# A change to a kernel

A Trainium2 kernel in Tile for eight cores. Each change is traced through the code before it is run; then its result is given, and at the end why.

## The inputs

From the reference program:

~~~python
kernel_name = 'mk_adj_resnorm_d4_adj_r2_b4bfcc'
~~~

The reference program's inputs, by name, type and shape, before any split over the cores:

~~~text
x: bfloat16 [128, 128, 128]
adj: bfloat16 [128, 128]
L0_gnn_Wg0: bfloat16 [128, 128]
L0_gnn_bg0: bfloat16 [128]
L0_gnn_Wg1: bfloat16 [128, 128]
L0_gnn_bg1: bfloat16 [128]
L0_gnn_Wih: bfloat16 [4, 512, 128]
L0_gnn_Whh: bfloat16 [4, 512, 128]
L0_gnn_bih: bfloat16 [4, 512]
L0_gnn_bhh: bfloat16 [4, 512]
L1_gnn_W: bfloat16 [128, 384]
L2_gnn_W1: bfloat16 [256, 128]
L2_gnn_b1: bfloat16 [256]
L2_gnn_g1: bfloat16 [256]
L2_gnn_be1: bfloat16 [256]
L2_gnn_W2: bfloat16 [128, 256]
L2_gnn_b2: bfloat16 [128]
L2_gnn_g2: bfloat16 [128]
L2_gnn_be2: bfloat16 [128]
L3_gnn_W: bfloat16 [3, 128, 128]
L3_gnn_bias: bfloat16 [128]
~~~

## The kernel

This version passes the check below.

~~~python
from contextlib import ExitStack
from concourse import mybir
from concourse.libnrt import CoreAddress
from concourse.replica_groups import get_dma_mask_from_physical, logical_to_physical_core_id
bf = mybir.dt.bfloat16
f32 = mybir.dt.float32
A = mybir.ActivationFunctionType
O = mybir.AluOpType
X = mybir.AxisListType.X
GROUPS = [list(range(8))]
EPS = 1e-5
NEG = -1e30
def input_shard_spec():
    return {"x": (("core_a", "core_b", "hbm"), None, None)}
def kernel(tc, ins, outs):
    nc = tc.nc
    ins = {k: v[tuple(slice(None) for _ in v.shape)] for k, v in ins.items()}
    V, S, G, T = nc.vector, nc.scalar, nc.gpsimd, nc.tensor
    pid = nc.partition_id()
    class Late:
        def __init__(self, eng):
            self.eng, self.anchor = eng, None
        def __getattr__(self, name):
            def call(*a, **k):
                i = getattr(self.eng, name)(*a, **k)
                if self.anchor is not None:
                    info = mybir.DependencyInfo(mybir.DependencyClass.NoSync, mybir.DependencyReason.DATA)
                    tc.add_manual_dep(i.ins, self.anchor.ins.name, info, reason="prefer the critical path")
                return i
            return call
    LV, LG = Late(nc.vector), Late(nc.gpsimd)
    with (
        ExitStack() as stack,
        tc.sbuf_pool(name="const", bufs=1) as cp,
        tc.sbuf_pool(name="work", bufs=2) as wp,
        tc.sbuf_pool(name="lp", bufs=1) as lp,
        tc.psum_pool(name="pg", bufs=4) as pgp,
        tc.psum_pool(name="pl", bufs=1) as plp,
    ):
        def pgt(dt=f32, n=512):
            return pgp.tile([128, n], dt, name="pg", tag="pg")
        def plt(k, dt=f32, n=512):
            return plp.tile([128, n], dt, name=f"pl{k}", tag=f"pl{k}")
        turn = [0]
        def pla(dt=f32, n=512):
            turn[0] += 1
            return plt(turn[0] % 4, dt, n)
        def misc(dt=f32, n=512):
            turn[0] += 1
            return pgt(dt, n) if turn[0] % 2 else plt(turn[0] // 2 % 4, dt, n)
        adj = cp.tile([128, 128], bf, name="adj")
        nc.sync.dma_start(out=adj[:], in_=ins["adj"])
        x = cp.tile([128, 16, 128], bf, name="x")
        def load_x(eng, q):
            eng.dma_start(
                out=x[:, 4 * q : 4 * q + 4, :], in_=ins["x"][4 * q : 4 * q + 4].rearrange("b t d -> t b d")
            )
        load_x(nc.sync, 0)
        S.preload_act_table(A.Exp)
        wg = cp.tile([128, 2, 128], bf, name="wg")
        bg = cp.tile([128, 2, 128], bf, name="bg")
        V.memset(bg[:], 0.0)
        nc.scalar.dma_start(out=wg[:, 0, :], in_=ins["L0_gnn_Wg0"])
        nc.scalar.dma_start(out=bg[0:1, 0, :], in_=ins["L0_gnn_bg0"].unsqueeze(0))
        nc.scalar.dma_start(out=wg[:, 1, :], in_=ins["L0_gnn_Wg1"])
        nc.scalar.dma_start(out=bg[0:1, 1, :], in_=ins["L0_gnn_bg1"].unsqueeze(0))
        wih_d = ins["L0_gnn_Wih"].rearrange("p r h -> (p r) h")
        whh_d = ins["L0_gnn_Whh"].rearrange("p r h -> (p r) h")
        wi1 = cp.tile([128, 4, 128], bf, name="wi1")
        nc.sync.dma_start(out=wi1[:], in_=wih_d[0:512, :].rearrange("(u k) h -> u k h", k=4))
        load_x(nc.sync, 1)
        wih = cp.tile([128, 12, 128], bf, name="wih")
        whh = cp.tile([128, 12, 128], bf, name="whh")
        nc.sync.dma_start(out=wih[:], in_=wih_d[512:2048, :].rearrange("(u k) h -> u k h", k=12))
        load_x(nc.sync, 2)
        nc.sync.dma_start(out=whh[:], in_=whh_d[512:2048, :].rearrange("(u k) h -> u k h", k=12))
        load_x(nc.sync, 3)
        wqkv = cp.tile([128, 384], bf, name="wqkv")
        nc.sync.dma_start(out=wqkv[:], in_=ins["L1_gnn_W"])
        w1 = cp.tile([128, 2, 128], bf, name="w1")
        nc.sync.dma_start(out=w1[:], in_=ins["L2_gnn_W1"].rearrange("(a c) d -> c a d", c=128))
        w2 = cp.tile([128, 256], bf, name="w2")
        nc.sync.dma_start(out=w2[:], in_=ins["L2_gnn_W2"])
        w3 = cp.tile([128, 3, 128], bf, name="w3")
        nc.sync.dma_start(out=w3[:], in_=ins["L3_gnn_W"].rearrange("k f o -> f k o"))
        bnp = cp.tile([6, 128], bf, name="bnp")
        nc.sync.dma_start(out=bnp[0:2, :], in_=ins["L2_gnn_g1"].rearrange("(a c) -> a c", c=128))
        nc.sync.dma_start(out=bnp[2:4, :], in_=ins["L2_gnn_be1"].rearrange("(a c) -> a c", c=128))
        nc.sync.dma_start(out=bnp[4:5, :], in_=ins["L2_gnn_g2"].unsqueeze(0))
        nc.sync.dma_start(out=bnp[5:6, :], in_=ins["L2_gnn_be2"].unsqueeze(0))
        b3 = cp.tile([1, 128], bf, name="b3")
        nc.sync.dma_start(out=b3[:], in_=ins["L3_gnn_bias"].unsqueeze(0))
        ident = cp.tile([128, 128], bf, name="ident")
        G.memset(ident[:], 0.0)
        G.affine_select(out=ident[:], in_=ident[:], compare_op=O.not_equal, fill=1.0, base=0, pattern=[[-1, 128]], channel_multiplier=1)
        onec = cp.tile([128, 1], bf, name="onec")
        V.memset(onec[:], 1.0)
        nhalf = cp.tile([128, 16], f32, name="nhalf")
        V.memset(nhalf[:], -0.5)
        bl = cp.tile([8, 4, 128], bf, name="bl")
        G.dma_start(out=bl[0:4, :, :], in_=ins["L0_gnn_bih"].rearrange("p (g u) -> g p u", u=128))
        G.dma_start(out=bl[4:8, :, :], in_=ins["L0_gnn_bhh"].rearrange("p (g u) -> g p u", u=128))
        ind = cp.tile([128, 4], bf, name="ind")
        V.memset(ind[:], 0.0)
        for half, bases in ((slice(0, 2), (1, 5)), (slice(2, 4), (0, 4))):
            for base in bases:
                G.affine_select(out=ind[:, half], in_=ind[:, half], compare_op=O.not_equal, fill=1.0, base=base, pattern=[[2, 2]], channel_multiplier=-1)
        GATE = [1, 3, 0, 2]
        adjT = cp.tile([128, 128], bf, name="adjT")
        pt = pgt(bf, 1024)
        T.transpose(pt[:, 0:128], adj[:], ident[:])
        V.tensor_copy(adjT[:], pt[:, 0:128])
        rs = cp.tile([128, 128], bf, name="rs")
        V.memset(rs[:], 0.0)
        pr = pgt()
        T.matmul(pr[0:1, 0:128], onec[:], adjT[:], start=True, stop=True)
        V.tensor_copy(rs[0:1, :], pr[0:1, 0:128])
        def rep4(ap):
            return ap.unsqueeze(1).to_broadcast([128, 4, 128])
        def v4(ap):
            return ap.rearrange("p (a b) -> p a b", b=128)
        hT = [cp.tile([128, 4, 128], bf, name=f"hT{k}") for k in range(4)]
        xm = cp.tile([128, 16], f32, name="xm")
        xc = cp.tile([128, 16, 128], bf, name="xc")
        def gcn(q):
            ks = slice(4 * q, 4 * q + 4)
            p0 = pgt()
            for b in range(4):
                T.matmul(p0[:, b * 128 : (b + 1) * 128], x[:, 4 * q + b, :], adjT[:], start=(b == 0), stop=(b == 3))
            a0 = wp.tile([128, 512], bf, name="a0")
            V.tensor_copy(a0[:], p0[:])
            V.tensor_reduce(xm[:, ks], x[:, ks, :], X, O.add)
            G.tensor_scalar(xm[:, ks], xm[:, ks], -1.0 / 128, None, O.mult)
            G.tensor_tensor(xc[:, ks, :], x[:, ks, :], xm[:, ks].unsqueeze(2).to_broadcast([128, 4, 128]), O.add)
            yield
            p1 = pgt()
            T.matmul(v4(p1[:]), rs[:], rep4(bg[:, 0, :]), start=True, stop=False)
            for b in range(4):
                T.matmul(p1[:, b * 128 : (b + 1) * 128], a0[:, b * 128 : (b + 1) * 128], wg[:, 0, :], start=False, stop=(b == 3))
            h1 = wp.tile([128, 512], bf, name="h1")
            S.activation(h1[:], p1[:], A.Relu)
            yield
            p2 = pgt()
            for b in range(4):
                T.matmul(p2[:, b * 128 : (b + 1) * 128], h1[:, b * 128 : (b + 1) * 128], adjT[:], start=(b == 0), stop=(b == 3))
            a1 = wp.tile([128, 512], bf, name="a1")
            V.tensor_copy(a1[:], p2[:])
            yield
            p3 = pgt()
            T.matmul(v4(p3[:]), bg[:, 1, :], rep4(rs[:]), start=True, stop=False)
            T.matmul(p3[:], wg[:, 1, :], a1[:], start=False, stop=True)
            S.activation(hT[q][:].rearrange("p a b -> p (a b)"), p3[:], A.Relu)
            yield
        wi1T = cp.tile([128, 4, 128], bf, name="wi1T")
        wihT = cp.tile([128, 12, 128], bf, name="wihT")
        whhT = cp.tile([128, 12, 128], bf, name="whhT")
        def prep1():
            V.tensor_scalar(blg[0:8, :, :], bl[:], gsc[:], None, O.mult)
            p = pgt(bf, 1024)
            for k in range(4):
                T.transpose(p[:, k * 128 : (k + 1) * 128], wi1[:, k, :], ident[:])
            S.copy(wi1T[:].rearrange("p a b -> p (a b)").rearrange("p (u k) -> p k u", k=4), p[:, 0:512].rearrange("p (a b) -> p a b", b=128))
            V.tensor_scalar(wi1T[:, 2, :], wi1T[:, 2, :], 2.0, None, O.mult)
        blg = cp.tile([128, 4, 128], bf, name="blg")
        V.memset(blg[:], 0.0)
        gsc = cp.tile([8, 1], f32, name="gsc")
        V.memset(gsc[:], 1.0)
        for base in (-2, -6):
            G.affine_select(out=gsc[:], in_=gsc[:], compare_op=O.not_equal, fill=2.0, base=base, pattern=[[0, 1]], channel_multiplier=1)
        def prep2():
            for dst, src in ((wihT, wih), (whhT, whh)):
                dv = dst[:].rearrange("p a b -> p (a b)").rearrange("p (u k) -> p k u", k=12)
                for k0 in (0, 8):
                    n = min(8, 12 - k0)
                    p = pgt(bf, 1024)
                    for j in range(n):
                        T.transpose(p[:, j * 128 : (j + 1) * 128], src[:, k0 + j, :], ident[:])
                    (S.copy if dst is wihT else V.tensor_copy)(dv[:, k0 : k0 + n, :], p[:, : n * 128].rearrange("p (a b) -> p a b", b=128))
                V.tensor_scalar(dst[:, 2::4, :], dst[:, 2::4, :], 2.0, None, O.mult)
        def ltile(n, name):
            return lp.tile([128, n], bf, name=name, tag=name)
        class Step:
            def __init__(self, q, p, s, prev):
                self.q, self.p, self.s, self.prev = q, p, s, prev
                self.nw = 128 // p
                self.n = 4 * self.nw
                self.xin = hT[q][:, :, s : s + p * (self.nw - 1) + 1 : p]
                order = list(range(0 if s else 1, 4))
                per = 512 // self.n
                self.groups = [order[j : j + per] for j in range(0, len(order), per)]
            def x(self):
                n, p, s = self.n, self.p, self.s
                self.ps = []
                for j, slots in enumerate(self.groups):
                    ps = plt(self.q) if j == 0 else pgt()
                    self.ps.append(ps)
                    k0, m = slots[0], len(slots)
                    T.matmul(ps[:, : m * n].rearrange("p (m n) -> p m n", n=n), blg[:, p - 1, :], ind[:, k0 : k0 + m].unsqueeze(2).to_broadcast([128, m, n]), start=True, stop=False, skip_group_check=True)
                    for k, sl in enumerate(slots):
                        w = wi1T[:, GATE[sl], :] if p == 1 else wihT[:, (p - 2) * 4 + GATE[sl], :]
                        o = ps[:, k * n : k * n + n].rearrange("p (a b) -> p a b", b=self.nw)
                        T.matmul(o, w, self.xin, start=False, stop=(s == 0), skip_group_check=True)
            def h(self):
                q, n, p, s = self.q, self.n, self.p, self.s
                self.gt = wp.tile([128, 4 * n], bf, name=f"gt{q}", tag=f"gt{q}")
                for ps, slots in zip(self.ps, self.groups):
                    k0, m = slots[0], len(slots)
                    if s:
                        for k, sl in enumerate(slots):
                            T.matmul(ps[:, k * n : k * n + n], whhT[:, (p - 2) * 4 + GATE[sl], :], self.prev.hs[:, :n], start=False, stop=True, skip_group_check=True)
                    S.activation(self.gt[:, k0 * n : (k0 + m) * n], ps[:, : m * n], A.Tanh, scale=0.5)
            def gate(self, k):
                return self.gt[:, k * self.n : (k + 1) * self.n]
            def sig(self):
                sg = self.gt[:, (0 if self.s else self.n) : 3 * self.n]
                V.tensor_scalar(sg, sg, 0.5, 0.5, O.mult, O.add)
            def products(self):
                q, n = self.q, self.n
                self.cc = wp.tile([128, n], bf, name=f"C{q}", tag=f"C{q}")
                if self.s == 0:
                    V.tensor_tensor(self.cc[:], self.gate(2), self.gate(3), O.mult)
                    return
                self.u = lp.tile([128, n], bf, name=f"u{q}", tag=f"u{q}")
                self.w = lp.tile([128, n], bf, name=f"w{q}", tag=f"w{q}")
                V.tensor_tensor(self.u[:], self.gate(0), self.prev.cc[:], O.mult)
                V.tensor_tensor(self.w[:], self.gate(2), self.gate(3), O.mult)
            def c(self):
                if self.s:
                    V.tensor_tensor(self.cc[:], self.u[:], self.w[:], O.add)
            def tanh(self):
                q, n = self.q, self.n
                self.tc = wp.tile([128, n], bf, name=f"tc{q}", tag=f"tc{q}")
                S.activation(self.tc[:], self.cc[:], A.Tanh)
            def o(self):
                q, n = self.q, self.n
                if self.s < self.p - 1:
                    self.hs = wp.tile([128, n], bf, name=f"hs{q}", tag=f"hs{q}")
                    V.tensor_tensor(self.hs[:], self.gate(1), self.tc[:], O.mult)
                else:
                    win = lambda a: a.rearrange("p (a b) -> p a b", b=self.nw)
                    V.tensor_tensor(self.xin, win(self.gate(1)), win(self.tc[:]), O.mult)
        cen = cp.tile([128, 128], bf, name="cen")
        mask = cp.tile([128, 128], bf, name="mask")
        maskT = cp.tile([128, 128], bf, name="maskT")
        sel = cp.tile([128, 4, 128], bf, name="sel")
        nm = [cp.tile([128, 128], bf, name=f"nm{k}") for k in range(2)]
        vaug = [cp.tile([128, 4, 4, 33], bf, name=f"vaug{k}") for k in range(4)]
        def prep_attn():
            G.tensor_scalar(cen[:], ident[:], -1.0 / 128, None, O.add)
            yield
            for m, a in ((mask, adj), (maskT, adjT)):
                G.tensor_scalar(m[:], a[:], 0.0, NEG, O.is_equal, O.mult)
                yield
            sel4 = cp.tile([128, 4], bf, name="sel4")
            G.memset(sel4[:], 0.0)
            yield
            for h in range(4):
                G.affine_select(out=sel4[:], in_=sel4[:], compare_op=O.not_equal, fill=1.0, base=-32 * h, pattern=[[-1, 4]], channel_multiplier=1)
                yield
            G.tensor_copy(sel[:], sel4[:].unsqueeze(2).to_broadcast([128, 4, 128]))
            yield
            for k in range(2):
                G.memset(nm[k][:], 0.0)
                yield
            for k in range(4):
                G.memset(vaug[k][:].rearrange("p a b c -> p (a b) c")[:, :, 32:33], 1.0)
                yield
        epst = cp.tile([128, 1], f32, name="epst")
        V.memset(epst[:], EPS)
        def rsqrt(var, n, scale, name):
            ln = wp.tile([128, n], f32, name="ln", tag="ln" + name)
            S.activation(ln[:], var, A.Ln, bias=epst[:], scale=scale)
            rstd = wp.tile([128, n], f32, name="rstd", tag="rstd" + name)
            S.activation(rstd[:], ln[:], A.Exp, scale=-0.5)
            return rstd
        def rstd_of_centered(src4, name):
            ms = wp.tile([128, 4, 2], f32, name="ms", tag="ms" + name)
            st = wp.tile([128, 2, 6], f32, name="st", tag="st" + name)
            for b in (1, 3):
                V.bn_stats(st[:, b // 2, :], src4[:, b, :])
            for b in (1, 3):
                V.bn_aggr(ms[:, b, :], st[:, b // 2, :])
            for b in (0, 2):
                junk = wp.tile([128, 128], bf, name="junk", tag="junk" + name)
                S.activation(junk[:], src4[:, b, :], A.Square, scale=128.0**-0.5, accum_out=ms[:, b, 1:2])
            return rsqrt(ms[:, :, 1], 4, 1.0, name)
        def ln_stats(src4, name):
            st = wp.tile([128, 4, 6], f32, name="st", tag="st" + name)
            mv = wp.tile([128, 4, 2], f32, name="mv", tag="mv" + name)
            for b in range(4):
                V.bn_stats(st[:, b, :], src4[:, b, :])
            for b in range(4):
                V.bn_aggr(mv[:, b, :], st[:, b, :])
            return mv, rsqrt(mv[:, :, 1], 4, 1.0, name)
        x2 = cp.tile([128, 16, 128], bf, name="x2")
        aT = cp.tile([128, 16, 128], bf, name="aT")
        st1 = cp.tile([128, 2, 4, 6], f32, name="st1")
        def attn(q):
            P, Q = misc, lambda k, *a: misc(*a)
            qs = slice(4 * q, 4 * q + 4)
            py = Q(0)
            T.matmul(v4(py[:]), ident[:], xc[:, qs, :], start=True, stop=False)
            for b in range(4):
                T.matmul(py[:, b * 128 : (b + 1) * 128], hT[q][:, b, :], cen[:], start=False, stop=(b == 3))
            py4 = v4(py[:])
            rstd = rstd_of_centered(py4, "1")
            yield
            x1 = wp.tile([128, 4, 128], bf, name="x1", tag=f"x1_{q}")
            V.tensor_tensor(x1[:], py4, rstd[:].unsqueeze(2).to_broadcast([128, 4, 128]), O.mult)
            yield
            px = Q(1, bf, 1024)
            for b in range(4):
                T.transpose(px[:, b * 128 : (b + 1) * 128], x1[:, b, :], ident[:])
            x1T = wp.tile([128, 512], bf, name="x1T")
            S.copy(x1T[:], px[:, 0:512])
            yield
            qk = []
            for j in range(2):
                pq = Q(j)
                T.matmul(pq[:], wqkv[:, j * 128 : (j + 1) * 128], x1T[:], start=True, stop=True)
                qt = wp.tile([128, 512], bf, name="qk", tag=f"qk{j}")
                S.copy(qt[:], pq[:])
                qk.append(qt)
            pv = Q(0)
            for b in range(4):
                T.matmul(pv[:, b * 128 : (b + 1) * 128], x1T[:, b * 128 : (b + 1) * 128], wqkv[:, 256:384], start=(b == 0), stop=(b == 3))
            va = vaug[q]
            S.copy(va[:].rearrange("p a b c -> p (a b) c")[:, :, 0:32], pv[:].rearrange("p (a c) -> p a c", c=32))
            yield
            def scores(heads, m4, l, r, more):
                ps = [P() for _ in heads]
                for k in range(len(heads)):
                    T.matmul(v4(ps[k][:]), ident[:], rep4(m4[:]), start=True, stop=False, skip_group_check=True)
                for b in range(4):
                    bs = slice(b * 128, (b + 1) * 128)
                    for k, h in enumerate(heads):
                        hr = slice(32 * h, 32 * h + 32)
                        T.matmul(ps[k][:, bs], l[hr, bs], r[hr, bs], start=False, stop=not more, skip_group_check=True)
                return ps
            nmq = nm[q % 2]
            for heads in ((0, 1), (2, 3)):
                for h, ps in zip(heads, scores(heads, mask, qk[0], qk[1], False)):
                    V.tensor_reduce(nmq[:, 32 * h : 32 * h + 4], v4(ps[:]), X, O.max, negate=True)
                yield
            pn = Q(1, bf, 1024)
            T.transpose(pn[:, 0:128], nmq[:], ident[:])
            nt = wp.tile([128, 128], bf, name="nt")
            V.tensor_copy(nt[:], pn[:, 0:128])
            yield
            pT = [None] * 4
            for heads in ((0, 1), (2, 3)):
                pss = scores(heads, maskT, qk[1], qk[0], True)
                for b in range(4):
                    bs = slice(b * 128, (b + 1) * 128)
                    for h, ps in zip(heads, pss):
                        hr = slice(32 * h, 32 * h + 32)
                        T.matmul(ps[:, bs], sel[hr, b, :], nt[hr, :], start=False, stop=True, skip_group_check=True)
                for h, ps in zip(heads, pss):
                    pT[h] = wp.tile([128, 512], bf, name="pT", tag=f"pT{h}")
                    S.activation(pT[h][:], ps[:], A.Exp, scale=32.0**-0.5)
                yield
            y2 = wp.tile([128, 4, 128], bf, name="y2")
            for bp in range(2):
                po = Q(bp)
                for bb in range(2):
                    b = bp * 2 + bb
                    for h in range(4):
                        o0 = (bb * 4 + h) * 33
                        T.matmul(po[:, o0 : o0 + 33], pT[h][:, b * 128 : (b + 1) * 128], va[:, b, h, :], start=(bb == 0 and h == 0), stop=(bb == 1 and h == 3))
                pov = po[:, 0:264].rearrange("p (a c) -> p a c", c=33)
                rc = wp.tile([128, 8], f32, name="rc")
                V.reciprocal(rc[:], pov[:, :, 32])
                at = wp.tile([128, 8, 32], bf, name="at")
                V.tensor_tensor(at[:], pov[:, :, 0:32], rc[:].unsqueeze(2).to_broadcast([128, 8, 32]), O.mult)
                (V if q == 3 else G).tensor_tensor(
                    y2[:, 2 * bp : 2 * bp + 2, :].rearrange("p a b -> p (a b)"),
                    at[:].rearrange("p a b -> p (a b)"),
                    x1[:, 2 * bp : 2 * bp + 2, :].rearrange("p a b -> p (a b)"),
                    O.add,
                )
            yield
            mv, rstd = ln_stats(y2[:], "2")
            nms = wp.tile([128, 4], f32, name="nms")
            V.scalar_tensor_tensor(nms[:], mv[:, :, 0], -1.0, rstd[:], O.mult, O.mult)
            yield
            for b in range(4):
                if b % 2:
                    S.activation(x2[:, 4 * q + b, :], y2[:, b, :], A.Identity, bias=nms[:, b : b + 1], scale=rstd[:, b : b + 1])
                else:
                    (V if q == 3 else G).tensor_scalar(x2[:, 4 * q + b, :], y2[:, b, :], mv[:, b, 0:1], rstd[:, b : b + 1], O.subtract, O.mult)
            yield
            pg = Q(0)
            for b in range(4):
                T.matmul(pg[:, b * 128 : (b + 1) * 128], x2[:, 4 * q + b, :], ahT[:], start=(b == 0), stop=(b == 3))
            aq = aT[:, 4 * q : 4 * q + 4, :].rearrange("p a b -> p (a b)")
            S.copy(aq, pg[:])
            yield
            for hf in range(2):
                pz = Q(1 - hf)
                T.matmul(pz[:], w1T[:, hf * 128 : (hf + 1) * 128], aq, start=True, stop=True)
                V.bn_stats(st1[:, hf, q, :], pz[:])
            yield
        an = cp.tile([128, 128], f32, name="an")
        anT = cp.tile([128, 128], f32, name="anT")
        ad = cp.tile([128, 128], f32, name="ad")
        dg = cp.tile([128, 4], f32, name="dg")
        deg = cp.tile([128, 1], f32, name="deg")
        deg2 = cp.tile([128, 1], f32, name="deg2")
        dinv = cp.tile([128, 1], f32, name="dinv")
        t1 = cp.tile([128, 128], bf, name="t1")
        ahT = cp.tile([128, 128], bf, name="ahT")
        w1T = cp.tile([128, 256], bf, name="w1T")
        w2T = cp.tile([128, 2, 128], bf, name="w2T")
        bnc = cp.tile([128, 6], f32, name="bnc")
        a3 = cp.tile([128, 3, 128], bf, name="a3")
        w3m = cp.tile([128, 3], f32, name="w3m")
        w3c = cp.tile([128, 3, 128], bf, name="w3c")
        b3m = cp.tile([1, 1], f32, name="b3m")
        b3c = cp.tile([128, 128], bf, name="b3c")
        ones = cp.tile([128, 128], bf, name="ones")
        perm = cp.tile([128, 4, 128], bf, name="perm")
        def prep_l23():
            G.tensor_tensor(an[:], adj[:], ident[:], O.add)
            yield
            G.tensor_tensor(anT[:], adjT[:], ident[:], O.add)
            yield
            G.tensor_tensor(ad[:], adj[:], ident[:], O.mult)
            yield
            V.reduce_sum(dg[:, 0:1], an[:], axis=X)
            yield
            V.reduce_sum(dg[:, 1:2], anT[:], axis=X)
            yield
            V.reduce_sum(dg[:, 2:3], ad[:], axis=X)
            yield
            G.tensor_tensor(deg[:], dg[:, 0:1], dg[:, 1:2], O.add)
            yield
            G.tensor_tensor(deg2[:], deg[:], dg[:, 2:3], O.subtract)
            yield
            G.tensor_scalar(deg2[:], deg2[:], -1.0, None, O.add)
            yield
            G.tensor_tensor(dinv[:], deg2[:], nhalf[:, 0:1], O.pow)
            yield
            G.tensor_scalar(t1[:], an[:], dinv[:], None, O.mult)
            yield
            pa = pgt(bf, 1024)
            T.transpose(pa[:, 0:128], t1[:], ident[:])
            V.tensor_scalar(ahT[:], pa[:, 0:128], dinv[:], None, O.mult)
            yield
            pw = pgt(bf, 1024)
            T.transpose(pw[:, 0:128], w1[:, 0, :], ident[:])
            T.transpose(pw[:, 128:256], w1[:, 1, :], ident[:])
            T.transpose(pw[:, 256:384], w2[:, 0:128], ident[:])
            T.transpose(pw[:, 384:512], w2[:, 128:256], ident[:])
            V.tensor_copy(w1T[:], pw[:, 0:256])
            yield
            V.tensor_copy(w2T[:].rearrange("p a b -> p (a b)"), pw[:, 256:512])
            yield
            pn = pgt(bf, 1024)
            T.transpose(pn[:, 0:6], bnp[:], ident[0:6, 0:6])
            V.tensor_copy(bnc[:], pn[:, 0:6])
            yield
            G.tensor_tensor(a3[:, 0, :], adjT[:], ident[:], O.mult)
            yield
            G.affine_select(out=a3[:, 1, :], in_=adjT[:], compare_op=O.is_gt, fill=0.0, base=0, pattern=[[-1, 128]], channel_multiplier=1)
            yield
            G.affine_select(out=a3[:, 2, :], in_=adjT[:], compare_op=O.is_gt, fill=0.0, base=0, pattern=[[1, 128]], channel_multiplier=-1)
            yield
            V.tensor_reduce(w3m[:], w3[:], X, O.add)
            yield
            G.tensor_scalar(w3m[:], w3m[:], -1.0 / 128, None, O.mult)
            yield
            G.tensor_tensor(w3c[:], w3[:], w3m[:].unsqueeze(2).to_broadcast([128, 3, 128]), O.add)
            yield
            V.tensor_reduce(b3m[:], b3[:], X, O.add)
            yield
            G.tensor_scalar(b3m[:], b3m[:], -1.0 / 128, None, O.mult)
            yield
            G.memset(b3c[:], 0.0)
            yield
            G.tensor_scalar(b3c[0:1, :], b3[:], b3m[:], None, O.add)
            yield
            G.memset(ones[:], 1.0)
            yield
            G.memset(perm[:], 0.0)
            yield
            for r in range(2):
                for s in range(2):
                    G.tensor_copy(perm[:, 2 * r + s, 64 * s : 64 * s + 64], ident[:, r::2])
                    yield
        def emit(run, starts, period):
            order = [(t + k * period, k) for k in range(len(run)) for t in starts]
            for _, k in sorted(order):
                next(run[k])
        ET = mybir.EngineType
        with tc.manual_schedule(engines={ET.PE, ET.Activation, ET.DVE, ET.Pool}):
            steps = []
            last = [None] * 4
            for p in range(1, 5):
                for st in range(p):
                    for q in range(4):
                        last[q] = Step(q, p, st, last[q])
                        steps.append(last[q])
            extra = [g for f in (prep_attn, prep_l23) for g in (f(),)]
            def fill():
                while extra:
                    try:
                        next(extra[0])
                        return
                    except StopIteration:
                        extra.pop(0)
            N = len(steps)
            run = [gcn(q) for q in range(4)]
            def slot(t):
                if 0 <= t - 3 < N:
                    steps[t - 3].o()
                if 0 <= t - 1 < N:
                    steps[t - 1].sig()
                if 0 <= t - 2 < N:
                    steps[t - 2].c()
                if 0 <= t - 1 < N:
                    steps[t - 1].products()
                if t < N:
                    if steps[t].s == 0:
                        steps[t].x()
                    steps[t].h()
                if 0 <= t - 2 < N:
                    steps[t - 2].tanh()
                if t + 3 < N and steps[t + 3].s:
                    steps[t + 3].x()
                if t >= 8:
                    fill()
                    fill()
            first = [0, 0, prep1, 1, 0, 1, 0, 2, 1, "slot", 2, 1, 3, "slot", 2, prep2, 3, 2, "slot", 3, 3, "slot"]
            t = 0
            for f in first:
                if f == "slot":
                    slot(t)
                    t += 1
                elif isinstance(f, int):
                    next(run[f])
                else:
                    f()
            for t in range(t, N + 4):
                slot(t)
            while extra:
                fill()
            S.preload_act_table_set("natural_log_exp_and_others")
        emit([attn(q) for q in range(4)], [0, 1.8, 2.6, 3.8, 5.3, 6.8, 8.3, 8.8, 10, 11.5, 13.6, 15.2, 16.5, 17.5], 6.5)
        every = [cp.tile([128, 8, 512], bf, name=f"every{q}") for q in range(4)]
        rcvs = [cp.tile([128, 8, 4], f32, name="rcv1"), cp.tile([128, 8, 2], f32, name="rcv2")]
        cc = stack.enter_context(tc.collective(replica_groups=GROUPS, shared_outs=[t[:] for t in every + rcvs], sems=6))
        def exchange(k, dst, src):
            inc = cc.remote_dma_broadcast_einops(dst, src, remote_sem=cc.sems[k], repeat="R p f -> S p R f")
            cc.wait_inc(cc.sems[k], inc, acquire=[dst])
        def batch_norm(stats, nh, k, gamma, beta):
            mv = cp.tile([128, nh, 2], f32, name=f"bmv{k}")
            for h in range(nh):
                V.bn_aggr(mv[:, h, :], stats[:, h, :, :].rearrange("p a b -> p (a b)"))
            rcv = rcvs[k]
            exchange(4 + k, rcv[:], mv[:].rearrange("p a b -> p (a b)"))
            t = lambda name: cp.tile([128, nh], f32, name=name + str(k))
            sm = cp.tile([128, nh, 2], f32, name=f"sm{k}")
            V.tensor_reduce(sm[:].rearrange("p a b -> p (a b)"), rcv[:].rearrange("p r f -> p f r"), X, O.add)
            sq = t("sq")
            for h in range(nh):
                j = cp.tile([128, 8], f32, name=f"bj{k}{h}")
                V.scalar_tensor_tensor(j[:], rcv[:, :, 2 * h], 1.0, rcv[:, :, 2 * h], O.mult, O.mult, accum_out=sq[:, h : h + 1])
            a, b, ve = t("va"), t("vb"), t("ve")
            V.scalar_tensor_tensor(a[:], sm[:, :, 0], -0.125, sm[:, :, 0], O.mult, O.mult)
            V.tensor_tensor(b[:], sm[:, :, 1], sq[:], O.add)
            V.tensor_tensor(ve[:], a[:], b[:], O.add)
            V.tensor_scalar(ve[:], ve[:], 0.0, None, O.max)
            rs = rsqrt(ve[:], nh, 0.125, f"b{k}")
            sc, bi, m = t("sc"), t("bi"), t("bm")
            V.tensor_tensor(sc[:], rs[:], gamma, O.mult)
            V.scalar_tensor_tensor(m[:], sm[:, :, 0], 0.125, sc[:], O.mult, O.mult)
            V.tensor_tensor(bi[:], beta, m[:], O.subtract)
            nb = t("nb")
            V.tensor_tensor(nb[:], m[:], beta, O.subtract)
            return sc, bi, nb
        sc1, bi1, nb1 = batch_norm(st1, 2, 0, bnc[:, 0:2], bnc[:, 2:4])
        st2 = cp.tile([128, 1, 4, 6], f32, name="st2")
        oT = cp.tile([128, 16, 128], bf, name="oT")
        pos = []
        for q in range(4):
            hb = []
            for hf in range(2):
                pz = pgt()
                T.matmul(pz[:], w1T[:, hf * 128 : (hf + 1) * 128], aT[:, 4 * q : 4 * q + 4, :].rearrange("p a b -> p (a b)"), start=True, stop=True)
                hq = wp.tile([128, 512], bf, name="hq", tag=f"hq{hf}")
                if hf == 0:
                    S.activation(hq[:], pz[:], A.Relu, bias=bi1[:, 0:1], scale=sc1[:, 0:1])
                else:
                    V.tensor_scalar(hq[:], pz[:], sc1[:, 1:2], nb1[:, 1:2], O.mult, O.max)
                hb.append(hq)
            po = plt(q)
            pos.append(po[:])
            for hf in range(2):
                T.matmul(pos[q], w2T[:, hf, :], hb[hf][:], start=(hf == 0), stop=(hf == 1))
            V.bn_stats(st2[:, 0, q, :], pos[q])
        sc2, bi2, nb2 = batch_norm(st2, 1, 1, bnc[:, 4:5], bnc[:, 5:6])
        outb = cp.tile([128, 16, 128], bf, name="outb")
        def l3(q):
            qs = slice(4 * q, 4 * q + 4)
            oq = oT[:, qs, :].rearrange("p a b -> p (a b)")
            if q % 2 == 0:
                S.activation(oq, pos[q], A.Identity, bias=bi2[:], scale=sc2[:])
            else:
                V.tensor_scalar(oq, pos[q], sc2[:], bi2[:], O.mult, O.add)
            yield
            py = pgt()
            T.matmul(v4(py[:]), ident[:], x2[:, qs, :], start=True, stop=False)
            for b in range(4):
                T.matmul(py[:, b * 128 : (b + 1) * 128], oT[:, 4 * q + b, :], cen[:], start=False, stop=(b == 3))
            py4 = v4(py[:])
            rstd = rstd_of_centered(py4, "3")
            yield
            x3 = wp.tile([128, 4, 128], bf, name="x3")
            V.tensor_tensor(x3[:], py4, rstd[:].unsqueeze(2).to_broadcast([128, 4, 128]), O.mult)
            yield
            yk = wp.tile([128, 2, 3, 2, 2, 64], bf, name="yk")
            for a in range(2):
                for s in range(2):
                    pk = pgt()
                    T.matmul(pk[:, 0:384], x3[:, a * 2 + s, :], a3[:].rearrange("p a b -> p (a b)"), start=True, stop=True)
                    eng = S.copy if s == 0 else V.tensor_copy
                    eng(yk[:, a, :, :, s, :], pk[:, 0:384].rearrange("p (k i r) -> p k r i", k=3, r=2))
            yield
            po = plt(q)
            T.matmul(v4(po[:]), ones[:], rep4(b3c[:]), start=True, stop=False, skip_group_check=True)
            po5 = po[:].rearrange("p (a r f) -> p a r f", a=2, r=2)
            x3s = x3[:].rearrange("p (a s) f -> p a s f", s=2)
            for r in range(2):
                for s in range(2):
                    T.matmul(po5[:, :, r, :], perm[:, 2 * r + s, :], x3s[:, :, s, :], start=False, stop=False, skip_group_check=True)
                for a in range(2):
                    for k in range(3):
                        T.matmul(po5[:, a, r, :], yk[:, a, k, r, :, :].rearrange("p s i -> p (s i)"), w3c[:, k, :], start=False, stop=(k == 2), skip_group_check=True)
            po4 = v4(po[:])
            rstd = rstd_of_centered(po4, "4")
            yield
            V.tensor_tensor(outb[:, qs, :], po4, rstd[:].unsqueeze(2).to_broadcast([128, 4, 128]), O.mult)
            yield
        emit([l3(q) for q in range(4)], [0, 0.8, 2.8, 3.6, 6, 8.5], 3.2)
        for arm in tc.SwitchCoreId([ET.Pool]):
            me = arm.logical % 8
            phys = [logical_to_physical_core_id(arm.logical - me + r, arm.node_id_4) for r in range(8)]
            if me == 0:
                total = sum(get_dma_mask_from_physical(phys[r], phys[0]).bit_count() for r in range(1, 8))
                for q in range(4):
                    cc.wait_inc(cc.sems[q], total, acquire=[every[q][:]])
            else:
                dst = CoreAddress.from_physical(phys[0])
                for q in range(4):
                    cc.remote_dma(
                        every[q][:, me, :],
                        outb[:, 4 * q : 4 * q + 4, :].rearrange("p a b -> p (a b)"),
                        remote_sem=cc.sems[q],
                        pid=dst.pnc,
                        routing_id=dst.rid,
                        dma_engine_mask=get_dma_mask_from_physical(phys[me], phys[0]),
                    )
        with tc.If(pid == 0):
            for q in range(4):
                for r in range(8):
                    src = every[q][:, r, :] if r else outb[:, 4 * q : 4 * q + 4, :].rearrange("p a b -> p (a b)")
                    nc.sync.dma_start(
                        out=outs[0][r * 16 + 4 * q : r * 16 + 4 * q + 4, :, :].rearrange("(a s) (i r) f -> (s i) a (r f)", a=2, r=2),
                        in_=src.rearrange("p (a b) -> p a b", b=256),
                    )
~~~

## The check

Each version is built for the chip and then run in the instruction-level simulator with its race detector on. The run must end, and the outputs must be finite and agree with the reference within bounds. A version can fail by a data race, a semaphore race, a deadlock, NaN or inf, wrong values, a read of memory that it has not written, or a refusal by the build. The simulator fills memory that was never written with NaN and refuses most reads of bytes that still belong to an earlier tile. Tile gives a tile its slot at its first write; tiles of one tag take their slots in the order in which the code first writes them, while other ready work may be reordered; a deadlock over slots is found when the kernel is built.

## Change 1, to the kernel above

~~~diff
--- before.py
+++ after.py
@@ -545,7 +545,7 @@
             while extra:
                 fill()
             S.preload_act_table_set("natural_log_exp_and_others")
-        emit([attn(q) for q in range(4)], [0, 1.8, 2.6, 3.8, 5.3, 6.8, 8.3, 8.8, 10, 11.5, 13.6, 15.2, 16.5, 17.5], 6.5)
+        emit([attn(q) for q in range(4)], [0, 1.8, 2.6, 3.8, 5.3, 6.8, 8.3, 8.8, 10, 11.5, 13.6, 15.2, 16.5, 17.5], 1.5)
         every = [cp.tile([128, 8, 512], bf, name=f"every{q}") for q in range(4)]
         rcvs = [cp.tile([128, 8, 4], f32, name="rcv1"), cp.tile([128, 8, 2], f32, name="rcv2")]
         cc = stack.enter_context(tc.collective(replica_groups=GROUPS, shared_outs=[t[:] for t in every + rcvs], sems=6))
~~~

### Trace

1. The diff has one hunk. The last argument of `emit([attn(q) ...], [...14 starts...], 6.5)` becomes 1.5. No tile, shape or operand is added. What changes is the order in which the four `attn` generators are traced. That touches the `misc` PSUM rotation (`pg`, 4 buffers; `pl0..pl3`, 1 buffer each), the `work` tags (2 buffers) and `nm[q % 2]`.

2. Does each generator still end cleanly? `attn` has 14 yields: after rstd, x1, x1T, va, two mask passes, nt, two exp passes, y2, nms, x2, aq and bn_stats. There are 14 starts, so the counts match. Call the segments s0..s13.

3. Times are start + 1.5q.
   - q0: s3 3.8, s4 5.3, s5 6.8, s6 8.3, s7 8.8, s8 10.
   - q1: s3 5.3, s4 6.8, s5 8.3, s6 9.8, s8 11.5.
   - q2: s2 5.6, s3 6.8, s4 8.3, s5 9.8.
   - q3: s2 7.1, s3 8.3, s4 9.8.

   `sorted(order)` breaks ties by q. In doubles, 5.3+3.0 is a half-way case that rounds to even, giving exactly 8.3. 5.3+4.5 and 8.3+1.5 likewise agree.

4. Is `nm[0]` overwritten by q2 before q0 has read it? q0 s6 (`T.transpose(pn[:, 0:128], nmq[:], ident[:])`) and q2 s4 (`V.tensor_reduce(nmq[...])`) both sit at 8.3, and q0 is emitted first. q1 and q3 tie at 9.8 in the same way. The order kept by the tie leaves the values right; Tile orders the write after the read.

5. Work tiles that cross yields. `rstd1` lives from s0 to s1: q0 0–1.8, q1 1.5–3.3, q2 from 3.0, so at most two are live. `x1T` lives from s2 to s3: 2.6–3.8, 4.1–5.3, 5.6–6.8, which fits. `x1` has one tag per q.

6. `qk0` and `qk1` are written in s3 and last read in s8, by `scores(heads, maskT, qk[1], qk[0], True)` for heads (2, 3). q0 and q1 take both buffers. q2 writes its own at 6.8, but q0's last read is traced at 10. So `S.copy(qt[:], pq[:])` of q2 must wait until q0's s8 has run. Can q0 reach s8 while q2 waits? Reordering permits it, unless q0 needs a PSUM slot that stands behind a stuck tile of the same tag.

7. `misc` turns, counted from 0 (odd goes to `pg`, even to `pl[(turn//2)%4]`). Turns 1–15 cover everything up to q2 s2. Then:
   - 6.8: q0 s5 16 pl0, 17 pg; q1 s4 18 pl1, 19 pg; q2 s3 20 pl2 (pq), 21 pg (pq), 22 pl3 (pv).
   - 7.1: q3 s2 23 pg.
   - 8.3: q0 s6 24 pl0; q1 s5 25 pg, 26 pl1; q2 s4 27 pg, 28 pl2; q3 s3 29 pg (pq), 30 pl3 (pq), 31 pg (pv).
   - 8.8: q0 s7 32 pl0, 33 pg.
   - 9.8: q1 s6 34 pl1; q2 s5 35 pg, 36 pl2; q3 s4 37 pg, 38 pl3.
   - 10: q0 s8 39 pg, 40 pl0.

8. The `pl0` chain is 16, 24, 32, 40, all q0, so nothing is stuck there.

9. The `pg` chain has four slots, first written in code order. Turn 21 is q2's second `pq`; its copy waits for a `qk1` buffer, so it is held. Turns 23 and 25 pass. Turn 27 is first written by the mask matmul `T.matmul(v4(ps[k][:]), ident[:], rep4(m4[:]), ...)`, which needs no `qk`; its score matmuls need q2's `qk`, so it is held. Turn 29 is q3's first `pq`, behind q2 in tag `qk0`, so it is held. Turn 31 goes to `va` and is freed. Turn 33 belongs to q0 s7, whose operands exist, and is freed. Turn 35 is q2's s5 score tile, again waiting on q2's `qk`, and is held.

10. Slots 21, 27, 29 and 35 make four held out of four. Turn 39, q0's s8, must come after 35 and 37 in tag `pg`, so it gets no slot. The cycle: q0 s8 waits for a `pg` slot; those slots wait for q2's and q3's `qk` copies; those copies wait for buffers that q0 s8 (or q1 s8, traced at 11.5) would release. Another choice of ready work cannot break it, since 39 may not be first written before 35. The scheduler also has no freedom to give q2 a buffer early, because q1's release lies later still.

11. Remaining places: `nt`, `pT`, `y2` and later tiles come after the stall. The collectives and the tail are unchanged.

12. Weighing: the value order survives, by ties only. The slot cycle between `qk0`/`qk1` and `pg` holds on every schedule and should be met while the kernel is being built. The forecast is a deadlock.

Verdict before the run: it deadlocks (chance of passing: 4 in 100).

### Result

The version deadlocked.

~~~text
concourse.bass_interp.DeadlockException: Deadlock detected!
Tile qk_1479 (needed by I-1480, InstTensorCopy from kernel.py::322) is waiting for a slot of tag 'qk0' of pool 'work' (bufs=2); all of that tag's slots are held by qk_1371, qk_1428.
Tile qk_1483 (needed by I-1484, InstTensorCopy from kernel.py::322) is waiting for a slot of tag 'qk1' of pool 'work' (bufs=2); all of that tag's slots are held by qk_1375, qk_1432.
Tile pl2_1517 (needed by I-1519, InstMatmult from kernel.py::333) is waiting for a slot of tag 'pl2' (without tag= or offset=, a tile's tag is its name) of pool 'pl' (bufs=1); all of that tag's slots are held by pl2_1477.
Tile pl3_1587 (needed by I-1589, InstMatmult from kernel.py::333) is waiting for a slot of tag 'pl3' (without tag= or offset=, a tile's tag is its name) of pool 'pl' (bufs=1); all of that tag's slots are held by pl3_1534.
Tile pg_1586 (needed by I-1588, InstMatmult from kernel.py::333) is waiting for a slot of tag 'pg' (without tag= or offset=, a tile's tag is its name) of pool 'pg' (bufs=4); all of that tag's slots are held by pg_1481, pg_1516, pg_1530, pg_1572.
Tile pl0_1777 (needed by I-1779, InstMatmult from kernel.py::333) is waiting for a slot of tag 'pl0' (without tag= or offset=, a tile's tag is its name) of pool 'pl' (bufs=1); all of that tag's slots are held by pl0_1695.
Tile pl1_1801 (needed by I-1803, InstMatmult from kernel.py::333) is waiting for a slot of tag 'pl1' (without tag= or offset=, a tile's tag is its name) of pool 'pl' (bufs=1); all of that tag's slots are held by pl1_1719.
If the tiles on a line above must be live at the same time, raise bufs= for their tag or give some of them another tag.
Core 0, ins I-1520, InstMatmult from kernel.py::338 deadlocked waiting for instruction I-1480, InstTensorCopy from kernel.py::322 to complete in instruction I-1520
[cut]
~~~

## Trying a fix

Steps 6, 9 and 10 found this: `qk_1479` and `qk_1483` wait for two held buffers each, while `pg_1481`, `pg_1516`, `pg_1530` and `pg_1572` are turns 21, 27, 29 and 35. Each q needs its own slots; `y2` overlaps likewise, q2's at 14.5 before q0's last read at 15.2.

~~~diff
--- before.py
+++ after.py
@@ -319,5 +319,5 @@
                 pq = Q(j)
                 T.matmul(pq[:], wqkv[:, j * 128 : (j + 1) * 128], x1T[:], start=True, stop=True)
-                qt = wp.tile([128, 512], bf, name="qk", tag=f"qk{j}")
+                qt = wp.tile([128, 512], bf, name="qk", tag=f"C{q}")
                 S.copy(qt[:], pq[:])
                 qk.append(qt)
@@ -360,5 +360,5 @@
                     S.activation(pT[h][:], ps[:], A.Exp, scale=32.0**-0.5)
                 yield
-            y2 = wp.tile([128, 4, 128], bf, name="y2")
+            y2 = wp.tile([128, 4, 128], bf, name="y2", tag=f"tc{q}")
             for bp in range(2):
                 po = Q(bp)
~~~

Tags `C{q}` and `tc{q}` have two 1 KiB slots per q, free once the last `Step` of that q ends, so two `qk` tiles and one `y2` fit without new space. `nt`, `pT`, `mv` and `rstd` stay within two live tiles in traced order. The remaining risk is the `nm` reuse, which rests on the ties at 8.3 and 9.8; those keep the reads first. Chance of passing: 91 in 100.

The patched version passed the check.

The run confirms the repair as a whole and keeps the period at 1.5; no chip ran it. The `qk` tags cure the fault and leave out no part of the change. The `y2` tag adds room that no run tested alone: "`y2` overlaps likewise" holds for the overlap, but q0's read at 15.2 needs no new tile, so that wait closes no cycle. `nm[q % 2]` still rests on ties; four tiles would mend it.

## Why change 1 failed

The deciding rule is that tiles of one tag are first written in code order, which comes with the stated check. q0's last score pair therefore cannot take a `pg` slot ahead of the stalled tiles, although its read is what would free a `qk` buffer.

At 6.5 the two buffers were enough: q2 writes `qk` at 16.8, after q0's last read at 10, and q3 writes at 23.3, after q1's at 16.5.

On a chip. The build stops while the instructions are being ordered, so no program exists and nothing reaches a chip.

The trace in hindsight. Steps 6, 9 and 10 decided the result, and they hold. The first `pg` tile refused is turn 37, ahead of 39 in the same tag.

The pairing of `pg_1516` with `pl2_1517` also supports the tie order of steps 3 and 4. Had q2's mask pass been traced before q0's s6, with q3's s3 still after it, its pair would have begun at turn 24 or 26, with its `pl` tile in `pl0` or `pl1`. The patched version passes with the same period, so the sharing of `nm[q % 2]` that step 4 closed is not the fault.

To carry over. When a change shortens the period between interleaved generators, compare each tag's buffer count with the generators alive between that tile's write and last read. Then check whether stalled ones can fill a shared PSUM tag ahead of the read that would release it.
